# A change to a kernel

A Trainium2 kernel in raw Bass. Each change is traced through the code before it is run; then its result is given, and at the end why.

## The inputs

The reference program's inputs, by name, type and shape:

~~~text
x: float32 [2, 512, 256]
ctx_1024: float32 [2, 1024, 256]
mask_1x1xSxS2_ik0: int32 [1, 1, 512, 1024]
mask_BxSxS2_bk0: bool [2, 512, 1024]
L0_xattn_Wq: float32 [256, 256]
L0_xattn_bq: float32 [256]
L0_xattn_Wk: float32 [256, 256]
L0_xattn_bk: float32 [256]
L0_xattn_Wv: float32 [256, 256]
L0_xattn_bv: float32 [256]
L0_xattn_Wo: float32 [256, 256]
L0_xattn_bo: float32 [256]
L0_ffn_w_red: float32 [256, 16]
L0_ffn_wg: float32 [8, 16]
L0_ffn_W1: float32 [8, 256, 512]
L0_ffn_b1: float32 [8, 512]
L0_ffn_W2: float32 [8, 512, 256]
L0_ffn_b2: float32 [8, 256]
L1_xattn_Wq: float32 [256, 256]
L1_xattn_Wk: float32 [256, 256]
L1_xattn_Wv: float32 [256, 256]
L1_xattn_gq: float32 [256]
L1_xattn_bq: float32 [256]
L1_xattn_gk: float32 [256]
L1_xattn_bk: float32 [256]
L1_xattn_gv: float32 [256]
L1_xattn_bv: float32 [256]
L1_ffn_sg: float32 [704, 256]
L1_ffn_su: float32 [704, 256]
L1_ffn_sd: float32 [256, 704]
L1_ffn_rg: float32 [7, 704, 256]
L1_ffn_ru: float32 [7, 704, 256]
L1_ffn_rd: float32 [7, 256, 704]
L1_ffn_wr: float32 [7, 256]
L1_ffn_rb: float32 [7]
~~~

## The kernel

This version passes the check below. Parts that the changes do not touch are left out, as marked.

~~~python
from contextlib import ExitStack
import concourse.bass as bass
from concourse import mybir
F32 = mybir.dt.float32
BF16 = mybir.dt.bfloat16
I32 = mybir.dt.int32
U32 = mybir.dt.uint32
U8 = mybir.dt.uint8
ALU = mybir.AluOpType
ACT = mybir.ActivationFunctionType
AX = mybir.AxisListType.X
D = 256
H = 16
HD = 16
# ... lines 15 to 33 left out
NG = 4
ROW_MAX, ROW_MASK = HD + 1, HD + 3
C_COMPACT, C_MASK, C_MAX, C_GQ, C_BQ, C_GK, C_BK = range(7)
COLS = 7
MAGIC = float(0x5F3759DF)
CONSTS = 12
class Steps:
    def __init__(self, sem, n=0):
        self.sem, self.n = sem, n
# ... lines 43 to 47 left out
def build(nc, A, out):
    ctx = ExitStack()
    pe, dve, act, pool, sp = nc.tensor, nc.vector, nc.scalar, nc.gpsimd, nc.sync
    made = {}
    def sem(name):
        if name not in made:
            made[name] = ctx.enter_context(nc.semaphore(name))
        return made[name]
# ... lines 56 to 65 left out
    cols = sb("cols", [128, COLS, NG], F32)
    cb = sb("cb", [128, 4, NG], F32)
# ... lines 68 to 84 left out
    W = sb("W", [128, 8 * SLOT], F32)
    a0 = 4 * SLOT
    QT = W[:, a0:a0 + 4096].rearrange("p (g n) -> p g n", g=NG)
    KT = W[:, a0 + 4096:a0 + 6144].rearrange("p (g n) -> p g n", g=NG)
    PX = [PR[:, :].rearrange("p (i n) -> p i n", i=8), W[:, a0 + 6144:a0 + 10240].rearrange("p (i n) -> p i n", i=8)]
    NM = W[:, a0 + 10240:a0 + 11264].rearrange("p (i q n) -> p i q n", i=2, q=4)
    RB = [W[:, o:o + 2048].rearrange("p (t c) -> p t c", c=32 * H) for o in (a0 + 7168, a0 + 14336)]
    RW = W[:, a0 + 11264:a0 + 12288].rearrange("p (t c) -> p t c", c=D)
    CP = W[:, a0 + 6144:a0 + 9216].rearrange("p (i f n) -> p i f n", i=3, f=2)
    NV = W[:, a0 + 11264:a0 + 12288].rearrange("p (t c) -> p t c", c=D)
    mval0 = W[:, a0 + 11264:a0 + 11520]
    OB = W[:, a0 + 12288:a0 + 14336].rearrange("p (i q c) -> p i q c", i=2, c=D)
# ... lines 97 to 108 left out
    m1i = W[:, 13312:15360].bitcast(U8).rearrange("p (q n) -> p q n", q=8)
# ... lines 110 to 136 left out
    LG = sb("LG", [128, NT, 8], F32)
# ... lines 138 to 170 left out
    x_v = A["x"].rearrange("(t p) c -> p t c", p=128)
    xs1 = nc.dram_tensor("scratch_rows", [TILES1 * 128, ROW1], F32).ap()
    o_v = out[0:NB * S, :].rearrange("(t p) c -> p t c", p=128)
    ctx_v = A["ctxT"].rearrange("(k p) (b n) -> p k b n", p=128, b=NB)
# ... lines 175 to 181 left out
    LAYER0 = {"xn": 8, "xt": 4, "turned": 4, "kt": 48, "qt": 80, "q_ps": 4, "k_ps": 2, "masked": 16, "wp_0": 16, "wp_1": 16, "wp_2": 16, "bc": 32,
# ... lines 183 to 186 left out
    def at(l, name, n):
        return sem(name), l * LAYER0[name] + n
# ... lines 189 to 201 left out
        after = (["close1", "project1", "rows0_1", "x1_0", "q1_0"], ["rows1_1"])
# ... lines 203 to 228 left out
    for place, jobs in [(Q1_MADE, ["q1_1_0", "q1_1_1"])] + [(LATE_HEADS[g], [f"q1t1_{g}"]) for g in range(NG)]:
# ... lines 230 to 346 left out
        dve.wait_ge(sem(NORM_SEM[fast]), NORMS[fast][name])
    def settle_pool(p, ins):
        ins.then_inc(*p.up())
        pool.wait_ge(*p.now())
    def whole(steps):
        while True:
            try:
                next(steps)
            except StopIteration as end:
                return end.value
    def normal_dve(name, i, dst, src):
        c = COLUMN[name] + i
        return dve.tensor_scalar(dst, src, MV[:, c, 0:1], NW[:, 2, c:c + 1], ALU.subtract, ALU.mult)
    def normal_act(name, i, dst, src):
        c = COLUMN[name] + i
        return act.activation(dst, src, ACT.Identity, bias=NW[:, 4, c:c + 1], scale=NW[:, 2, c:c + 1])
    def load_proj(l, i):
        n = ("Wk", "Wv", "Wq", "Wo")[i]
        sp.dma_start(WP[:, i, :, :], A[f"L{l}_xattn_{n}" + "T" * (1 - l)].rearrange("(k p) n -> p k n", p=128)
                     ).then_inc(sem(f"wp_{i}"), 16)
    def load_rows(l):
        for i, n in enumerate(["bv", "bo"] if l == 0 else ["gv", "bv"]):
            sp.dma_start(BC[:, i, :], row_bc(A[f"L{l}_xattn_{n}"])).then_inc(sem("bc"), 16)
    def load0(e):
        o = e * EXP0
        sp.dma_start(W[:, o:o + 2 * F0].rearrange("p (k n) -> p k n", k=2),
                     A["L0_ffn_W1"][e].rearrange("(k p) n -> p k n", p=128)).then_inc(sem(f"w_{e}"), 16)
        sp.dma_start(W[:, o + 2 * F0:o + EXP0].rearrange("p (k n) -> p k n", n=D),
                     A["L0_ffn_W2"][e].rearrange("(k p) n -> p k n", p=128)).then_inc(sem(f"w_{e}"), 16)
    def load1(q, e):
        o = e * SLOT
        if e == 0:
            up = W[:, o:o + 4 * F1].rearrange("p (k n) -> p k n", k=2)
            q.dma_start(up, A["sguT"].rearrange("(k p) n -> p k n", p=128)).then_inc(sem("w_0"), 16)
        dn = W[:, o + 4 * F1:o + SLOT].rearrange("p (k n) -> p k n", n=D)
        d = A["sdT"] if e == 0 else A["rdT"][e - 1]
        q.dma_start(dn, d.rearrange("(k p) n -> p k n", p=128)).then_inc(sem(f"w_{e}"), 16)
    UPS = 3
    def up_weights(r):
        return (1 + r % UPS) * SLOT
    def load_up(r):
        if r >= UPS:
            sp.wait_ge(sem("up_x"), r - UPS + 1)
        e = sp.value_load(tei[0:1, r:r + 1], min_val=0, max_val=E1 - 1)
        o = up_weights(r)
        sp.dma_start(W[:, o:o + 4 * F1].rearrange("p (k n) -> p k n", k=2),
                     A["rguT"][bass.ds(e, 1), :, :].rearrange("a (k p) n -> p (a k) n", p=128)
                     ).then_inc(sem(f"up_w_{r % UPS}"), 16)
    def key_counts_half(bank, b, mu, hf):
        for q in range(4):
            m = pe.matmul(PS[:, bank, :], onesb[:, :], mu[:, b * 4 + q, hf * 512:(hf + 1) * 512],
                          start=(q == 0), stop=(q == 3))
        return m
    def key_counts_pe(b, mu):
        key_counts_half(6, b, mu, 0)
        return key_counts_half(7, b, mu, 1)
    def key_counts_dve(n, c):
        flat = PS[:, 6:8, :].rearrange("p a n -> p (a n)")
        dve.tensor_reduce(fsum[:, n:n + 1], flat[:, 0:3 * FK], AX, ALU.add).then_inc(sem("counted"), 1)
        dve.tensor_copy(c, flat[:, 3 * FK:SK]).then_inc(sem("counted"), 1)
    def key_counts_rest(v, n, c, u):
        some, left, both = fsum[:, n:n + 1], fsum[:, 4 + n:5 + n], fsum[:, 7:8]
        dve.tensor_scalar(u, c, -1.0, 512.0, ALU.mult, ALU.add).then_inc(*v.up())
        settle(v, dve.tensor_reduce(left, c, AX, ALU.add))
        yield
        settle(v, dve.tensor_tensor(u, u, c, ALU.mult))
        settle(v, dve.tensor_reduce(fsum[:, 3:4], u, AX, ALU.add))
        yield
        settle(v, dve.tensor_tensor(some, some, fsum[:, 3:4], ALU.add))
        settle(v, dve.tensor_scalar(some, some, 0.0, None, ALU.is_equal))
        yield
        settle(v, dve.tensor_scalar(left, left, 0.0, None, ALU.is_gt))
        settle(v, dve.tensor_tensor(some, some, left, ALU.mult))
        if n:
            settle(v, dve.tensor_tensor(both, both, some, ALU.mult))
        else:
            settle(v, dve.tensor_copy(both, some))
        if n == 2:
            dve.tensor_copy(flags[:, 0:1], both).then_inc(sem("flag"), 1)
    def mask_keys(g):
# ... lines 427 to 437 stand in the diff
        for i in range(2):
# ... lines 439 to 463 stand in the diff
        sp.dma_start(b1r, A["L0_ffn_b1"].rearrange("e (j n) -> (e j) n", n=128)).then_inc(sem("small2"), 16)
        sp.dma_start(wrT[:, :], A["L0_ffn_w_redT"]).then_inc(sem("small2"), 16)
        sp.dma_start(wr[:, :, :], A["L1_ffn_wrT"].rearrange("(k p) g -> p k g", p=128),
                     allow_slow_non_contiguous=True).then_inc(sem("small2"), 16)
        sp.dma_start(rbb[:, :], row_bc(A["L1_ffn_rb"])).then_inc(sem("small2"), 16)
    def pool_start():
        c = sem("consts")
        pool.memset(ident[:, :], 0.0).then_inc(c, 1)
        pool.memset(onesb[:, :], 1.0).then_inc(c, 1)
        pool.memset(upper[:, :], 1.0).then_inc(c, 1)
        pool.wait_ge(c, 3)
        pool.affine_select(out=ident[:, :], in_=ident[:, :], compare_op=ALU.not_equal, fill=1.0, base=0,
                           pattern=[[-1, 128]], channel_multiplier=1).then_inc(c, 1)
        pool.affine_select(out=upper[:, :], in_=upper[:, :], compare_op=ALU.is_gt, fill=0.0, base=0,
                           pattern=[[1, 128]], channel_multiplier=-1).then_inc(c, 1)
        for dst, pattern in ((iota_e, [[1, 16]]), (iota_j, [[128, 8]]), (iota_t, [[1, TILES1]])):
            pool.iota(dst[:, :], pattern=pattern, base=0, channel_multiplier=0,
                      allow_small_or_imprecise_dtypes=True).then_inc(c, 1)
        pool.memset(one8[:, :], 1.0).then_inc(c, 1)
        pool.memset(NM[:, :, :, :], 0.0).then_inc(c, 1)
        pool.memset(BSZ, 0.0).then_inc(c, 1)
        pool.wait_ge(c, CONSTS - 1)
        pool.memset(iota_j[:, 0:1], -1.0).then_inc(c, 1)
        pool.wait_ge(sem("col"), 16)
        kt = KT[:, :, :].rearrange("p g n -> p (g n)")
        pool.tensor_copy(kt, cols[:, C_MAX, 0:1].to_broadcast([128, NG * NB * FK])).then_inc(sem("consts"), 1)
        deviations_pool(pool_own, "x0_1", 4)
        pool.wait_ge(sem("small2"), 80)
        pool.tensor_tensor(wgq[:, :], wgT[:, :], wgT[:, :], ALU.mult).then_inc(sem("wg_sq"), 1)
        pool.wait_ge(sem("small"), 16)
        pool.tensor_copy(bsp[:, 0, :], bsf).then_inc(sem("bias_parts"), 1)
        for s in range(2):
            pool.wait_ge(sem("bias_parts"), 2 * s + 1)
            pool.tensor_tensor(bsf, bsf, bsp[:, s, :], ALU.subtract).then_inc(sem("bias_parts"), 1)
            pool.wait_ge(sem("bias_parts"), 2 * s + 2)
            pool.tensor_copy(bsp[:, s + 1, :], bsf).then_inc(sem("bias_parts"), 1)
        pool.wait_ge(sem("bias_parts"), 5)
        pool.dma_start(bd.rearrange("s e n -> e s n"), bsp).then_inc(sem("bd"), 16)
        pool.wait_ge(sem("bd"), 16)
        pool.wait_ge(c, CONSTS)
        pool.dma_start(BS[0:3, :], bd.rearrange("s e n -> s (e n)")).then_inc(sem("bs"), 16)
        pool.memset(RB[1], 0.0).then_inc(sem("pads"), 1)
        pool.wait_ge(sem("pads"), 1)
        pool.iota(RB[1][:, 0, R_TOKEN:R_TOKEN + 1].bitcast(I32), pattern=[[0, 1]], base=NB * S, channel_multiplier=1
                  ).then_inc(sem("pads"), 1)
    def act_start():
        act.dma_start(cols[:, :, :], A["cols"]).then_inc(sem("col"), 16)
# ... lines 511 to 519 stand in the diff
                           ).then_inc(sem("compact"), 1)
        act.wait_ge(sem("stats"), NORMS[True]["x0_0"])
        for i in (2, 3):
# ... lines 523 to 528 stand in the diff
        act.wait_ge(sem("stats"), NORMS[True]["x0_1"])
        for i in (2, 3):
            normal_act("x0_1", i, XN[:, 4 + i, :], X[:, 4 + i, :]).then_inc(sem("xn"), 1)
# ... lines 532 to 541 stand in the diff
        act.activation(CP[:, 1 + n // 2, f, :], PS[:, bank, :], ACT.Identity, bias=cb[:, 0, f:f + 1], scale=0.25
                       ).then_inc(sem("compact"), 1)
    def mask_cast(q0, q1):
        for q in range(q0, q1):
            act.activation(mu1[:, q, :], m1i[:, q, :], ACT.Copy).then_inc(sem("mu1"), 1)
    def load_keys0():
        act.dma_start(WP[:, 0, :, :], A["L0_xattn_WkT"].rearrange("(k p) n -> p k n", p=128)).then_inc(sem("wp_0"), 16)
        for b in range(NB):
            act.dma_start(CTf[:, :, b * FK:(b + 1) * FK], ctx_v[:, :, b, SK - FK:SK]).then_inc(sem("ct"), 16)
        act.dma_start(WP[:, 1, :, :], A["L0_xattn_WvT"].rearrange("(k p) n -> p k n", p=128)).then_inc(sem("wp_1"), 16)
        act.dma_start(WP[:, 2, :, :], A["L0_xattn_WqT"].rearrange("(k p) n -> p k n", p=128)).then_inc(sem("wp_2"), 16)
    def keys_out(g, bank):
        act.wait_ge(*at(1, "k_ps", g + 1))
        act.activation(KT[:, g, :], PS[:, bank, :], ACT.Identity, bias=cb[:, 3, g:g + 1], scale=cols[:, C_GK, g:g + 1]
                       ).then_inc(sem("kt"), 1)
    def queries_turned(b, g, bank):
        return act.activation(QT[:, g, 512 * b:512 * b + 512], PS[:, bank, :], ACT.Identity, bias=cb[:, 2, g:g + 1],
                              scale=cb[:, 1, g:g + 1])
    def queries_out(n, bank):
        act.wait_ge(*at(1, "q_ps", n + 1))
        return queries_turned(n // 4, n % 4, bank)
    def pe_start():
        def values_pair(j0):
            for j in (j0, j0 + 1):
                m = projected(4 + j // 2, j, 1, CTf, KCOLS[j])
            m.then_inc(sem("vals_ps"), 1)
        pe.wait_ge(sem("wp_0"), 16)
        pe.wait_ge(sem("ct"), 32)
        for f in range(2):
            projected_T(f, 0, f, CTf).then_inc(sem("k_ps"), 1)
        pe.wait_ge(*at(0, "wp_1", 16))
        values_pair(0)
        pe.wait_ge(sem("consts"), CONSTS)
        pe.wait_ge(*at(0, "xn", 4))
        for k in range(2):
            turn4(2 + k, [XN[:, j, :] for j in range(4)], k).then_inc(sem("turned"), 1)
        pe.wait_ge(*compact(0, 1))
        pe.wait_ge(sem("wp_2"), 16)
        pe.wait_ge(*at(0, "xt", 2))
        projected_T(0, 2, 0, XT[:, :, 0:512]).then_inc(sem("q_ps"), 1)
        pe.wait_ge(sem("mu0"), 2)
        key_counts_pe(0, mu0).then_inc(sem("count"), 1)
        projected_T(1, 2, 1, XT[:, :, 0:512]).then_inc(sem("q_ps"), 1)
        values_pair(2)
    def turn_second():
        pe.wait_ge(*at(0, "xn", 8))
        pe.wait_ge(sem("counted"), 3)
        for k, bank in ((0, 3), (1, 6)):
            turn4(bank, [XN[:, 4 + j, :] for j in range(4)], k).then_inc(sem("turned"), 1)
    def queries_second(f):
        if f == 0:
            pe.wait_ge(*at(0, "xt", 4))
        else:
            pe.wait_ge(sem("vals"), 2)
        projected_T(3 + f, 2, f, XT[:, :, 512:1024]).then_inc(sem("q_ps"), 1)
    def dve_start():
        v = own
        dve.wait_ge(sem("col"), 16)
        dve.tensor_scalar(cb[:, 1, :], cols[:, C_GQ, :], 0.25, None, ALU.mult).then_inc(*v.up())
        dve.tensor_scalar(cb[:, 2, :], cols[:, C_BQ, :], 0.25, None, ALU.mult).then_inc(*v.up())
        dve.tensor_tensor(cb[:, 3, :], cols[:, C_BK, :], cols[:, C_MAX, :], ALU.add).then_inc(*v.up())
        dve.wait_ge(*v.now())
        dve.tensor_tensor(cb[:, 2, :], cb[:, 2, :], cols[:, C_MASK, :], ALU.add).then_inc(*v.up())
        dve.tensor_scalar(cb[:, 0, :], cols[:, C_COMPACT, :], 0.25, None, ALU.mult).then_inc(sem("col_bias"), 1)
        settle(v, dve.memset(VR[:, 0:4 * VT], 1.0))
        settle(v, dve.memset(ones16[:, :], 1.0))
        dve.wait_ge(sem("x0"), 16)
        whole(statistics(v, "x0_0", [X[:, t, :] for t in range(4)]))
        for i in (0, 1):
            normal_dve("x0_0", i, XN[:, i, :], X[:, i, :]).then_inc(sem("xn"), 1)
        for i in range(2):
            dve.wait_ge(sem(f"m0_{i}"), 16)
            dve.tensor_scalar(mu0[:, 2 * i:2 * i + 2, :], m0i[:, 2 * i:2 * i + 2, :], 0.0, None, ALU.not_equal
                              ).then_inc(sem("mu0"), 1)
        dve.wait_ge(*at(0, "turned", 2))
        dve.tensor_copy(XT[:, 1, 0:512], PS[:, 3, :]).then_inc(sem("xt"), 1)
        dve.wait_ge(sem("x1"), 16)
        for t in range(4):
            dve.bn_stats(ST[:, COLUMN["x0_1"] + t, :], X[:, 4 + t, :]).then_inc(*v.up())
        dve.wait_ge(*v.now())
        for t in range(COLUMN["x0_1"], COLUMN["x0_1"] + 4):
            dve.bn_aggr(MV[:, t, :], ST[:, t, :]).then_inc(sem("aggregated"), 1)
        values(0)
        values(1)
        dve.wait_ge(sem("count"), 1)
        dve.tensor_scalar(mval0, PS[:, 7, FK:2 * FK], 0.0, -1.0e30, ALU.is_equal, ALU.mult).then_inc(sem("counted"), 1)
        key_counts_dve(0, mc[0][:, 0, :])
        dve.wait_ge(sem("stats"), NORMS[True]["x0_1"])
        dve.wait_ge(sem("aggregated"), 4)
        for i in (0, 1):
            normal_dve("x0_1", i, XN[:, 4 + i, :], X[:, 4 + i, :]).then_inc(sem("xn"), 1)
    def values(j):
        if j == 0:
            dve.wait_ge(*at(0, "bc", 32))
        dve.wait_ge(sem("vals_ps"), j // 2 + 1)
        dve.tensor_tensor(by_value(VV[:, j, :]), by_head(half(4 + j // 2, j)), by_head(BC[:, 0, :]), ALU.add
                          ).then_inc(sem("vals"), 1)
    def by_value(row):
        return row[:, 0:H * VW].rearrange("p (h v) -> p h v", v=VW)[:, :, 0:HD]
    def dve_wg():
        dve.wait_ge(*m_full("wg"))
        ps = PS[:, m_bank("wg"), :]
        dve.tensor_copy(b1c[:, :], ps[:, 24:56]).then_inc(sem("b1"), 1)
        dve.tensor_copy(wgs[:, :, :].rearrange("p a e -> p (a e)"), ps[:, 0:24]).then_inc(sem("m_free"), 1)
    def deviations_pool(p, name, n):
        c = slice(COLUMN[name], COLUMN[name] + 4)
        less, b, y, t, shift = (NW[:, i, c] for i in range(5))
        pool.wait_ge(sem("aggregated"), n)
        pool.tensor_scalar(less, MV[:, c, 0], -1.0, None, ALU.mult).then_inc(*p.up())
        settle_pool(p, pool.tensor_scalar(b, MV[:, c, 1], EPS, None, ALU.add))
        settle_pool(p, pool.tensor_scalar(y.bitcast(I32), b.bitcast(I32), -0.5, MAGIC, ALU.mult, ALU.add))
        for _ in range(3):
            settle_pool(p, pool.tensor_tensor(t, y, y, ALU.mult))
            settle_pool(p, pool.tensor_tensor(t, t, b, ALU.mult))
            settle_pool(p, pool.tensor_scalar(t, t, -0.5, 1.5, ALU.mult, ALU.add))
            settle_pool(p, pool.tensor_tensor(y, y, t, ALU.mult))
        pool.wait_ge(sem("stats"), NORMS[True][name] - 1)
        pool.tensor_tensor(shift, less, y, ALU.mult).then_inc(sem("stats"), 1)
    def early_pool():
        p = pool_own
        pool.wait_ge(*m_freed("wg"))
        y, t, a = (wgt[:, i, :] for i in range(3))
        settle_pool(p, pool.tensor_scalar(a, wgs[:, 2, :], 1e-8, None, ALU.max))
        settle_pool(p, pool.tensor_scalar(y.bitcast(I32), a.bitcast(I32), -0.5, MAGIC, ALU.mult, ALU.add))
        for _ in range(4):
            settle_pool(p, pool.tensor_tensor(t, y, y, ALU.mult))
            settle_pool(p, pool.tensor_tensor(t, t, a, ALU.mult))
            settle_pool(p, pool.tensor_scalar(t, t, -0.5, 1.5, ALU.mult, ALU.add))
            settle_pool(p, pool.tensor_tensor(y, y, t, ALU.mult))
        for k in range(2):
            pool.tensor_tensor(WGC[:, k, :], wgs[:, k, :], y, ALU.mult).then_inc(sem("wgc"), 1)
        pool.wait_ge(*at(0, "xn", 8))
        pool.wait_ge(*at(0, "bc", 32))
        for t in range(NT):
            pool.tensor_tensor(X[:, t, :], X[:, t, :], BC[:, 1, :], ALU.add).then_inc(sem("x_bo"), 1)
    def pe_scores(l, s, i):
# ... lines 678 to 681 left out
        if i == 0:
            if l == 0 and s:
                pe.wait_ge(*at(0, "qt", 48 if s < 4 else 80))
# ... lines 685 to 687 left out
        for q in range(2):
            c = 512 * b + 128 * (2 * (i // 4) + q)
            m = pe.matmul(PS[:, bank, q * FK:(q + 1) * FK], QT[r:r + 32, g, c:c + 128],
                          KT[r:r + 32, g, b * FK:(b + 1) * FK], start=True, stop=True)
        m.then_inc(sem("m_full"), 1)
    def pe_weights(l, s, k):
# ... lines 694 to 698 left out
        pe.matmul(PS[:, bank, :], KT[r:r + 32, g, b * FK + kb * 128:b * FK + (kb + 1) * 128],
                  QT[r:r + 32, g, 512 * b:512 * (b + 1)], start=True, stop=True).then_inc(sem("e_full"), 1)
    def pe_turn_max(l, s):
# ... lines 702 to 705 left out
        for q in range(4):
            m = pe.transpose(PS[:, 7, q * 128:(q + 1) * 128], NM[:, s % 2, q, :], ident[:, :])
# ... lines 708 to 756 left out
    def pe_beside(l, n, gap):
# ... lines 758 to 786 left out
        else:
# ... lines 788 to 795 left out
            for g in range(NG):
# ... lines 797 to 801 left out
    def pe_first():
        pe.wait_ge(*at(0, "kt", 48))
        pe.wait_ge(*at(0, "masked", 16))
        pe.wait_ge(*compact(1, 1))
# ... lines 806 to 816 left out
        pe.wait_ge(*compact(2, 1))
# ... lines 818 to 850 left out
    def dve_top(l, s, i):
# ... lines 852 to 854 left out
        dve.tensor_reduce(NM[:, s % 2, q:q + 2, c], PS[:, m_bank(use), :].rearrange("p (q n) -> p q n", q=2), AX, ALU.max
                          ).then_inc(sem("m_free"), 1)
    def dve_add_max(l, s):
        dve.wait_ge(*full(7, ("max", l, s)))
        qt = QT[:, s % 4, 512 * (s // 4):512 * (s // 4) + 512]
        freed(7, dve.tensor_tensor(qt, qt, PS[:, 7, :], ALU.add))
    def dve_divide(l, s, v):
# ... lines 862 to 865 left out
        dst = OB[:, b, :, 64 * g:64 * (g + 1)].rearrange("p q (j d) -> p q j d", d=HD)
        freed(7, dve.tensor_tensor(dst, o[:, :, :, 0:HD], bb(rlf[:, :, :], HD), ALU.mult))
# ... lines 868 to 983 left out
    def act_weights(l, s, k):
        use = ("weights", l, s, k)
        act.wait_ge(*e_full(use))
        if (l, s, k) == (0, 1, 0):
            act.wait_ge(*at(0, "qt", 80))
# ... lines 989 to 1028 left out
    def act_beside(l, n, gap):
        if l == 0:
            if n < 2 and gap in (0, 2):
                q = 4 + 2 * n + gap // 2
                mask_cast(q, q + 1)
# ... lines 1034 to 1037 left out
        else:
# ... lines 1039 to 1055 left out
            for g in range(NG):
# ... lines 1057 to 1138 left out
    def dve_general(l, v):
# ... lines 1140 to 1163 left out
        for b in range(NB):
# ... lines 1165 to 1168 left out
            for c in range(3):
                dst = KTg[:, :, c * 512:(c + 1) * 512] if c < 2 else QTg
                gi, scale = (0, 1.0) if c < 2 else (1, 0.25)
                if l == 0:
                    for fb in range(2):
                        turn()
                        dve.tensor_scalar(dst[:, fb, :], PS[:, fb, :], col[:, gi, fb:fb + 1], scale, ALU.add, ALU.mult
                                          ).then_inc(answered, 1)
                else:
# ... lines 1178 to 1180 left out
                    for k in range(2):
                        settle(v, dve.tensor_scalar(dst[:, k, :], PS[:, k, :], col[:, 2 * gi, k:k + 1],
                                                    col[:, 2 * gi + 1, k:k + 1], ALU.mult, ALU.add))
                        m = dve.tensor_scalar(dst[:, k, :], dst[:, k, :], scale, None, ALU.mult)
# ... lines 1185 to 1241 left out
    def act_general(l):
        batch, blocks = general_turns(l)
        for b in range(NB):
            for qb in range(4):
                for h in range(H):
                    act.wait_ge(*at(l, "g_answered", b * batch + blocks[qb] + 2 * h + 1))
                    act.activation(SMg, SMg, ACT.Exp, bias=nmx[:, :]).then_inc(sem("g_exp"), 1)
    def sp_general(l):
        batch, blocks = general_turns(l)
        for i, n in enumerate(["bk", "bq"] if l == 0 else ["gk", "bk", "gq", "bq"]):
            sp.dma_start(col[:, i, :], A[f"L{l}_xattn_{n}"].rearrange("(k p) -> p k", p=128),
                         allow_slow_non_contiguous=True).then_inc(sem("g_col"), 16)
        for i, n in ((0, "Wk"), (2, "Wq")) if l == 0 else ((0, "Wk"), (1, "Wv"), (2, "Wq")):
            sp.dma_start(WP[:, i, :, :], A[f"L{l}_xattn_{n}" + "T" * (1 - l)].rearrange("(k p) n -> p k n", p=128)
                         ).then_inc(sem("g_wp"), 16)
        if l == 1:
            for i, n in enumerate(["gv", "bv"]):
                sp.dma_start(BC[:, i, :], row_bc(A[f"L1_xattn_{n}"])).then_inc(sem("g1_bc"), 16)
        for b in range(NB):
# ... lines 1261 to 1264 left out
            for qb in range(4):
                sp.wait_ge(*at(l, "g_mb", 4 * b + qb + 1))
                if l == 0:
                    sp.dma_start(MIg, A["mask0"][qb * 128:(qb + 1) * 128, :]).then_inc(sem("g_mask"), 16)
                else:
                    sp.dma_start(MUg, A["mask1"][b, qb * 128:(qb + 1) * 128, :]).then_inc(sem("g_mask"), 16)
# ... lines 1271 to 1293 left out
    def choose_experts(v, u):
        l, t0, nt, n, bank = ROUTINGS[u]
        ts = slice(t0, t0 + nt)
        lg, m1, m2 = LG[:, ts, 0:n], rs[:, 0, ts], rs[:, 1, ts]
        r2, idx = yield from first_max(v, u, lg, m1)
        if l == 0:
            dve.tensor_tensor(OHb[:, 0, ts, :], r2, idx, ALU.is_equal).then_inc(sem("onehot"), 1)
            dve.tensor_tensor(lg, lg, bb(m1, n), ALU.subtract).then_inc(sem("lg"), 1)
# ... lines 1302 to 1312 left out
        dve.tensor_tensor(rs[:, 3, :], m2, m1, ALU.subtract).then_inc(sem("lg"), 1)
# ... lines 1314 to 1476 left out
    def ffn0_act(tiles, beside):
# ... lines 1478 to 1483 left out
        for i in tiles:
# ... lines 1485 to 1487 left out
            for j in range(NJ0):
                c = (i % E0) * NJ0 + j
                act.activation(HT0[:, i % 2, j, :], PS[:, up_bank(i), j * 128:(j + 1) * 128], ACT.Gelu, bias=b1c[:, c:c + 1]
# ... lines 1491 to 1695 left out
    def fast_pe():
# ... lines 1697 to 1716 left out
        def mid(i):
# ... lines 1718 to 1726 left out
            elif i == 15:
                claim(7, "q1t0_2")
                filled(7, turned_heads(7, RB[0], 2))
                pe.wait_ge(*at(1, "qt", 1))
                turned_heads(5, RB[0], 3).then_inc(sem("q_ps"), 1)
        def first_maxima(i, part):
            if (i, part) == (15, "up"):
                pe.wait_ge(*at(1, "qt", 1))
# ... lines 1735 to 1745 left out
        def beside(i):
# ... lines 1747 to 1751 left out
            elif 7 <= i < 11:
# ... lines 1753 to 1755 left out
                else:
                    pe.wait_ge(*at(1, "kt", i - 7))
# ... lines 1758 to 1772 left out
        pe.wait_ge(*at(1, "qt", 2))
# ... lines 1774 to 1781 left out
    def again_pe():
# ... lines 1783 to 1791 left out
        for g in range(NG):
            turned_heads((5, 2, 0, 1)[g], RB[0], g).then_inc(sem("again_turned"), 1)
        pe.wait_ge(sem("again_xt"), 2 + NG)
        for n in range(12):
            g, i = n // 8, n % 8
            pe.wait_ge(sem("again_xt"), 2 + NG + n + (n > 9))
            if n == 10:
                for q in range(4):
                    m = pe.transpose(PS[:, 7, q * 128:(q + 1) * 128], NM[:, 0, q, :], ident[:, :])
                m.then_inc(sem("again_turned"), 1)
                pe.wait_ge(sem("again_xt"), 2 + NG + n + 1)
            r = 32 * (i % 4)
            for q in range(2):
                c = 128 * (2 * (i // 4) + q)
                m = pe.matmul(PS[:, 0, q * FK:(q + 1) * FK], QT[r:r + 32, g, c:c + 128], KT[r:r + 32, g, 0:FK],
                              start=True, stop=True)
            m.then_inc(sem("again_turned"), 1)
        pe.wait_ge(sem("again_xt"), 2 + NG + 13)
# ... lines 1810 to 1834 left out
    def fast_dve():
# ... lines 1836 to 1859 left out
        def beside(i):
# ... lines 1861 to 1888 left out
            elif i == 10:
                for n in range(3):
                    dve.wait_ge(*at(1, "kt", n + 1))
# ... lines 1892 to 1906 left out
            elif i == 14:
                dve.wait_ge(*at(1, "kt", 4))
# ... lines 1909 to 1913 left out
    def again_dve(v):
# ... lines 1915 to 1926 left out
        dve.wait_ge(sem("again_xt"), 2 + NG)
        turns = 2 + NG
        for n in range(12):
            g, i = n // 8, n % 8
            if n == 10:
                turns += 1
                dve.wait_ge(sem("again_turned"), turns)
                qt = QT[:, 0, 0:512]
                dve.tensor_tensor(qt, qt, PS[:, 7, :], ALU.add).then_inc(sem("again_xt"), 1)
# ... lines 1936 to 1938 left out
            dve.tensor_reduce(NM[:, g, q:q + 2, c], PS[:, 0, :].rearrange("p (q n) -> p q n", q=2), AX, ALU.max
# ... lines 1940 to 1977 left out
    def fast_act():
# ... lines 1979 to 1987 left out
        def beside(i):
# ... lines 1989 to 2012 left out
            elif i == 14:
                queries_out(0, 5).then_inc(sem("qt"), 1)
                act.wait_ge(*full(6, "q1t0_1"))
                freed(6, queries_turned(0, 1, 6))
            elif i == 15:
# ... lines 2018 to 2020 left out
                queries_turned(0, 3, 5).then_inc(sem("qt"), 1)
# ... lines 2022 to 2026 left out
    def again_act():
# ... lines 2028 to 2039 left out
        for g in range(NG):
# ... lines 2041 to 2145 left out
    def general_dve():
# ... lines 2147 to 2153 left out
        dve.wait_ge(*at(0, "qt", 80))
# ... lines 2155 to 2244 left out
    def tiles1(n):
# ... lines 2246 to 2265 left out
        def act_way():
            def take_y(r):
# ... lines 2268 to 2271 left out
                act.activation(YO[:, r % 2, :], PS[:, 6, 0:D], ACT.Identity, scale=slots[:, r, 1:2]).then_inc(sem("y1_out"), 1)
# ... lines 2273 to 2350 left out
def column_constants(i, np):
    def spread(x):
        c = np.zeros((NG, 4, 32), np.float32)
        c[:, :, 0:HD] = x
        return c.reshape(NG, 128).T
    def row(r, x):
        c = np.zeros((NG, 4, 32), np.float32)
        c[:, :, r] = x
        return c.reshape(NG, 128).T
    def vector(n):
        return spread(np.asarray(i[n]).reshape(NG, 4, HD))
    compact = np.concatenate([np.asarray(i[n], np.float32).reshape(2, 128) for n in ("L0_xattn_bq", "L0_xattn_bk")]).T
    kinds = [compact, row(ROW_MASK, 1.0), row(ROW_MAX, -1.0), vector("L1_xattn_gq"), vector("L1_xattn_bq"), vector("L1_xattn_gk"),
             vector("L1_xattn_bk")]
    return np.ascontiguousarray(np.stack(kinds, 1))
def laid_out(i, np):
    c = np.ascontiguousarray
    a = {
# ... lines 2369 to 2371 left out
        "mask1": c(i["mask_BxSxS2_bk0"]),
# ... lines 2373 to 2389 left out
    a["cols"] = column_constants(i, np)
    return a
def kernel(**inputs):
# ... lines 2393 to 2397 left out
    aps = {n: nc.dram_tensor("in_" + n, v.shape, mybir.dt.from_np(v.dtype), kind="ExternalInput").ap()
           for n, v in arrays.items()}
    out = nc.dram_tensor("out", [NB * S + 128, D], F32, kind="ExternalOutput").ap()
# ... lines 2401 to 2403 left out
~~~

## The check

Each version is built for the chip and then run in the instruction-level simulator with its race detector on. The run must end, and the outputs must be finite and agree with the reference within bounds. A version can fail by a data race, a semaphore race, a deadlock, NaN or inf, wrong values, a read of memory that it has not written, or a refusal by the build. The simulator fills memory that was never written with NaN and refuses most reads of bytes that still belong to an earlier tile.

## Change 1, to the kernel above

~~~diff
--- before.py
+++ after.py
@@ -427,11 +427,11 @@
         kt = KT[:, g, :].rearrange("p (b n) -> p b n", b=NB)
         dve.scalar_tensor_tensor(kt, masked1[:, :, :], cols[:, C_MASK, 0:1], kt, ALU.mult, ALU.add).then_inc(sem("masked"), 1)
     def compact(kind, f):
-        return sem("compact"), NG + 2 * kind + f + 1
-    def spread(dst, kind, r, f=None):
+        return sem("compact"), (2, 6, 8)[kind] + f + 1
+    def spread(q, dst, kind, r, f=None):
         if f is None:
-            return sp.dma_start(dst[0:128:2, r::2, :], CP[64 * r:64 * r + 64, kind, :, :])
-        return sp.dma_start(dst[0:128:2, 2 * f + r, :], CP[64 * r:64 * r + 64, kind, f, :])
+            return q.dma_start(dst[0:128:2, r::2, :], CP[64 * r:64 * r + 64, kind, :, :])
+        return q.dma_start(dst[0:128:2, 2 * f + r, :], CP[64 * r:64 * r + 64, kind, f, :])
     def sp_start():
         sp.dma_start(X[:, 0:4, :], x_v[:, 0:4, :]).then_inc(sem("x0"), 16)
         mask0 = A["mask0"].rearrange("(q p) n -> p q n", p=128)
@@ -439,25 +439,21 @@
             sp.dma_start(m0i[:, 2 * i:2 * i + 2, :], mask0[:, 2 * i:2 * i + 2, :]).then_inc(sem(f"m0_{i}"), 16)
         sp.dma_start(X[:, 4:8, :], x_v[:, 4:8, :]).then_inc(sem("x1"), 16)
         load_rows(0)
-        small_loads()
-        sp.wait_ge(sem("consts"), CONSTS + 1)
-        sp.wait_ge(*compact(0, 1))
-        for r in range(2):
-            spread(KT, 0, r).then_inc(sem("kt"), 16)
+        sp.dma_start(m1i, A["mask1"].rearrange("b (q p) n -> p (b q) n", p=128)).then_inc(sem("m1"), 16)
         sp.wait_ge(*compact(1, 0))
-        spread(QT[:, :, 0:512], 1, 0, 0).then_inc(sem("kt"), 16)
-        spread(QT[:, :, 0:512], 1, 1, 0).then_inc(sem("qt"), 16)
+        spread(sp, QT[:, :, 0:512], 1, 0, 0).then_inc(sem("kt"), 16)
+        spread(sp, QT[:, :, 0:512], 1, 1, 0).then_inc(sem("qt"), 16)
         sp.wait_ge(sem("counted"), 1)
         sp.dma_start(KT[ROW_MASK:128:32, :, :].rearrange("p g (b n) -> p (g b) n", n=FK),
                      mval0[0:4, :].unsqueeze(1).to_broadcast([4, NG * NB, FK])).then_inc(sem("masked"), 16)
         sp.wait_ge(*compact(1, 1))
         for r in range(2):
-            spread(QT[:, :, 0:512], 1, r, 1).then_inc(sem("qt"), 16)
-        sp.dma_start(m1i, A["mask1"].rearrange("b (q p) n -> p (b q) n", p=128)).then_inc(sem("m1"), 16)
+            spread(sp, QT[:, :, 0:512], 1, r, 1).then_inc(sem("qt"), 16)
+        small_loads()
         load_proj(0, 3)
         sp.wait_ge(*compact(2, 1))
         for r in range(2):
-            spread(QT[:, :, 512:1024], 2, r).then_inc(sem("qt"), 16)
+            spread(sp, QT[:, :, 512:1024], 2, r).then_inc(sem("qt"), 16)
     def small_loads():
         sp.dma_start(wgT[:, :], A["L0_ffn_wgT"]).then_inc(sem("small2"), 16)
         sp.dma_start(bsf, A["L0_ffn_b2"]).then_inc(sem("small"), 16)
@@ -511,9 +507,8 @@
         load_keys0()
         act.wait_ge(sem("consts"), 10)
         act.wait_ge(sem("col"), 16)
-        zeros = NM[:, :, :, :].rearrange("p i q n -> p (i q n)")
-        for g in range(NG):
-            act.activation(QT[:, g, :], zeros, ACT.Identity, bias=cols[:, C_MASK, 0:1]).then_inc(sem("compact"), 1)
+        preset_queries(0)
+        preset_queries(1)
         for f in range(2):
             act.wait_ge(*at(0, "k_ps", f + 1))
             act.activation(CP[:, 0, f, :], PS[:, f, :], ACT.Identity, bias=cols[:, C_COMPACT, 2 + f:3 + f]
@@ -523,6 +518,12 @@
             normal_act("x0_0", i, XN[:, i, :], X[:, i, :]).then_inc(sem("xn"), 1)
         act.wait_ge(*at(0, "turned", 1))
         act.activation(XT[:, 0, 0:512], PS[:, 2, :], ACT.Copy).then_inc(sem("xt"), 1)
+        act.wait_ge(*compact(0, 1))
+        act.wait_ge(sem("consts"), CONSTS + 1)
+        for r in range(2):
+            spread(act, KT, 0, r).then_inc(sem("kt"), 16)
+        preset_queries(2)
+        preset_queries(3)
         act.wait_ge(sem("col_bias"), 1)
         for f in range(2):
             queries_compact(f, f)
@@ -532,10 +533,12 @@
         act.wait_ge(*at(0, "turned", 3))
         act.activation(XT[:, 0, 512:1024], PS[:, 3, :], ACT.Copy).then_inc(sem("xt"), 1)
         act.wait_ge(sem("m1"), 16)
-        mask_cast(0, 2)
         for f in range(2):
             queries_compact(2 + f, 3 + f)
-            mask_cast(2 + f, 3 + f)
+            mask_cast(2 * f, 2 * f + 2)
+    def preset_queries(g):
+        zeros = NM[:, :, :, :].rearrange("p i q n -> p (i q n)")
+        act.activation(QT[:, g, :], zeros, ACT.Identity, bias=cols[:, C_MASK, 0:1]).then_inc(sem("compact"), 1)
     def queries_compact(n, bank):
         act.wait_ge(*at(0, "q_ps", n + 1))
         f = n % 2
~~~

### Trace

1. The hunks, in order.
- `compact`: the offset `NG + 2 * kind` (4, 6, 8) becomes `(2, 6, 8)[kind]`; semaphore `compact`.
- `spread` takes a queue `q`; access patterns on `CP`, `KT`, `QT` unchanged.
- `sp_start`: the `m1i` load moves up behind `load_rows(0)`; `small_loads()` moves down behind the `compact(1, 1)` spreads; the waits `consts >= CONSTS + 1` and `compact(0, 1)` and the two `KT` spreads leave SP. Touches `m1`, `small`, `small2`, `kt`, `masked`.
- `act_start`: only presets 0 and 1 of `QT` stay at the top.
- `act_start`: the two waits and two `KT` spreads now stand on ACT, followed by presets 2 and 3.
- `mask_cast` calls regrouped; `preset_queries` added.

2. Does `compact` still count right? ACT increments: presets 0, 1 give 1, 2; `CP[:, 0, f]` give 3, 4; presets 2, 3 give 5, 6; `queries_compact(0, 0)`, `(1, 1)` give 7, 8; `(2, 3)`, `(3, 4)` give 9, 10. The waits: `compact(0, 1)` = 2+1+1 = 4, `compact(1, 0)` = 7, `compact(1, 1)` = 8, `compact(2, 1)` = 10. Each matches its writer. All increments come from ACT activations, and the Trainium skill, PSUM — Partial Sum Buffer, gives the ScalarE queue as strict FIFO with engine-attached increments firing on completion. PE's `pe.wait_ge(*compact(0, 1))` before it rewrites bank 0 still means both reads of banks 0 and 1 are done.

3. Are presets 2 and 3 ordered before other writers of `QT`? SP's first spread into `QT` waits for value 7, above 5 and 6. `QT[:, 2f + r]` with f = 1 is written after value 8. The preset input `NM` is zeroed by the tenth `consts` increment and covered by `consts >= 10`. PE reads `QT` after `pe_first` waits `compact(1, 1)`, and `dve_top` rewrites `NM` only after those scores, so the zeros are read first.

4. The `KT` spreads on ACT. They read `CP[:, 0]`, written by ACT itself; `act.wait_ge(*compact(0, 1))` closes that. They overwrite bytes that Pool fills with `pool.tensor_copy(kt, cols[:, C_MAX, 0:1]...)`. The `consts` count: 3 memsets, 2 selects (5), 3 iotas (8), `one8`, `NM`, `BSZ` (11), `iota_j` (12), the fill (13). `act.wait_ge(sem("consts"), CONSTS + 1)` is 13. A plain SBUF to SBUF copy on the ACT queue is legal. `kt` still receives 16+16 from these and 16 from `spread(sp, QT[:, :, 0:512], 1, 0, 0)`: 48, the value `pe_first` waits for, which only all three give.

5. The wait removed from SP also guarded the mask-row DMA into `KT[ROW_MASK:128:32, :, :]`, which overwrites the Pool fill. Is it still behind the fill? SP waits `compact(1, 0)` = 7 first. Increments 5 to 7 are issued by ACT after its wait on `consts >= 13`, so the order holds through ACT. Against the ACT spreads: `ROW_MASK` = 19, so partitions 19, 51, 83, 115, all odd; the spreads write `dst[0:128:2, ...]`, even partitions. No byte is shared.

6. The early `m1i` load. `m1i` is `W[:, 13312:15360]`: 2048 floats, 8192 bytes, 8 rows of 1024. It is now issued with no wait before it. Who else touches those columns at the start? `KT`, `QT`, `NM`, `CP` are placed from `a0 = 4 * SLOT`. The largest printed view ends at `a0 + 16384`, inside `8 * SLOT`, so `SLOT >= 4096` and `a0 >= 16384`. Every `a0` view lies above column 15360. The places of `m0i`, `mu0`, `b1r`, `bsf`, `bsp`, `BSZ` (lines 97 to 136) are left out; an overlap with them cannot be tested. The only reader shown, `mask_cast`, follows `act.wait_ge(sem("m1"), 16)`, met by this one DMA.

7. The late `small_loads()`. Consumers: `pool.wait_ge(sem("small2"), 80)` (five loads: `wgT`, `b1r`, `wrT`, `wr`, `rbb`) and `small >= 16`. Can SP's earlier waits depend on what Pool does after them? SP needs `compact` 7 and 8 and `counted >= 1`. Value 7 needs `col_bias`, `q_ps` 1, which needs `xt` 2 and `compact` 4; ACT's `xt` increment precedes its new waits. `consts` 13 needs only `col`. `counted` needs `count`, and DVE's `values(0)`, `values(1)` need `bc` 32 (`load_rows(0)`, still early) and `vals_ps` 1. Value 8 needs `q_ps` 2; whether the `x0_1` statistics wait lies before it or not, `deviations_pool(pool_own, "x0_1", 4)` precedes the `small2` wait and needs only `aggregated` 4 and `stats` 1. No cycle appears. After the loads SP waits for value 10, which needs `m1`, `turned` 3 and `q_ps` 3, 4; `turn_second` and `queries_second` wait on `xn`, `counted`, `xt`, `vals`, none from Pool's late part. Where PE issues the "wg" matmuls is left out; if they precede these, they wait on loads already issued before SP's wait for 10.

8. Do the delayed loads overwrite something live? Their targets are written later than before, by the same DMAs. `pool.memset(RB[1], 0.0)` also moves later, into `a0 + 14336` onward, which no other printed view covers; `BS[0:3, :]` follows `consts >= 12`. The printed readers of `wgT` and `bsf` keep their waits; readers of `wr`, `rbb`, `wrT`, `b1r` are left out.

9. `mask_cast`. Before: rows 0, 1, then 2, then 3. After: f = 0 casts rows 0, 1 and f = 1 casts rows 2, 3. Four `mu1` increments in the same order, under the same `m1` wait; `act_beside` goes on with rows 4 to 7. Rows 0 and 1 are written one activation later. Formerly the `m1` wait also implied SP's waits (`counted >= 1`, `compact` 8); could `mu1` overwrite bytes still read, such as `mu0`? The casts now follow `q_ps` 3, and PE issues that after `turn_second`, which waits `counted >= 3`; `turned >= 3` stands before them as well. That is a stronger condition than the lost one.

10. Could ACT's new waits stall the chain? Value 4 is its own earlier increment; `consts` 13 needs the `cols` DMA, issued first in `act_start`. Both are met without PE or DVE.

11. Weighing. The counts of `compact`, `kt`, `qt` (16 + 32 + 32 = 80) and `mu1` agree with their waits, and no wait cycle was found. The riskiest new access among the printed lines is the mask-row DMA into `KT` without its direct wait on the Pool fill; `sp.wait_ge(*compact(1, 0))` together with `act.wait_ge(sem("consts"), CONSTS + 1)` closes it. The remaining doubt is the unguarded `m1i` load against views whose places are left out, which would show as a data race. On the printed lines the version should pass.

Verdict before the run: it passes the check (chance of passing: 70 in 100).

### Result

The version failed with a semaphore race.

~~~text
SemaphoreRace: SP (I-947) increments semaphore 122:qt from 48 to 64 and is not ordered after PE (I-131)'s wait for it >= 48, which can be met by SP (I-933) (incremented it to 16), SP (I-937) (incremented it to 32), SP (I-938) (incremented it to 48) and also by SP (I-937) (incremented it to 32), SP (I-938) (incremented it to 48) and this update: on hardware the wait may pass after either.
~~~

## Trying a fix

The message says that PE's wait `qt >= 48` (I-131) should count SP's I-933, I-937 and I-938, but SP's fourth increment, I-947, may take the place of I-933. Those are the three 16-counts of the first-half `QT` spreads; I-947 is the first spread after `compact(2, 1)`. That wait proves no DMA landed. Likely, the old `m1i` load behind the three spreads supplied the order: its completion on all engines, then ACT's `m1 >= 16`, then `compact` 9 and 10. Change 1 moved that load ahead of them. A repair must order the fourth increment after the first three. SP waiting for its own `qt >= 48` there does so and keeps the early load. The ACT and SP shares of `kt` are all counted by `kt >= 48`, so they need no such wait.

~~~diff
--- before.py
+++ after.py
@@ -453,4 +453,5 @@
         load_proj(0, 3)
         sp.wait_ge(*compact(2, 1))
+        sp.wait_ge(sem("qt"), 48)
         for r in range(2):
             spread(sp, QT[:, :, 512:1024], 2, r).then_inc(sem("qt"), 16)
~~~

At the new wait only three `qt` increments have been issued, so 48 means all three landed. I-947 and the spread after it then come after every increment that PE's wait counted, and the total stays 80. The wait needs only SP's own earlier DMAs, so it adds no cycle. The remaining risk is a second fault hidden so far, such as the early `m1i` load meeting a view in left-out lines, or another order that the old load position carried. Chance of passing: 82 in 100.

The patched version passed the check.

The patched version passed, so SP's new wait orders the later increments; it was not run on a chip. It cures the fault and keeps the early `m1i` load; the last two spreads no longer overlap the first three counted on `qt`. ACT could wait for the same value before `queries_compact(2, 3)` instead (not run). "A repair must order the fourth increment after the first three" is too strict: an order after PE's wait would also do. "That wait proves no DMA landed" is too wide: `compact` 10 still follows `m1 >= 16`, but covers none of `qt`.

## Why change 1 failed

An increment that a wait did not count is safe when it comes after the wait, or after the increments that the wait counted. That is the rule of semaphore waits that the check applies. The Trainium skill, DMA: Bandwidth & Descriptors, says that an engine's semaphore write lands after its earlier writes; this is what let a later load, likely on all 16 engines, vouch for the spreads before it. By the same page a chip could read stale `QT` (not run).

The trace in hindsight. Step 9 came closest: "Formerly the `m1` wait also implied SP's waits". It tested the loss only for `mu1`, and missed that the wait also stood for the DMAs issued on SP before the `m1i` load. "That is a stronger condition than the lost one" holds for the two SP waits that step 9 names, but `q_ps` 3 and `counted >= 3` do not imply `qt` = 48.

Step 6 treated the move only as a possible overlap. Step 11 took a right total of `qt` to be enough and looked for the risk in the mask-row DMA, and no step visited the printed wait `48 if s < 4 else 80`. In step 10, "Both are met without PE or DVE" is too wide, though harmless: `compact` 4 follows ACT's wait for `k_ps` 2, which PE makes, but ACT has passed that wait before it reaches the new ones. Following `sp.wait_ge(*compact(2, 1))` backward for anything that implies completed `qt` spreads would have found, on the printed lines, only the `m1` wait.

The doubt of step 11, the unguarded early `m1i` load, stands in the patched version too, and the simulator accepts it.

To carry over. When a DMA is moved earlier on its queue, list what a wait on its semaphore used to imply about the DMAs issued before it. For each semaphore fed by several DMAs and waited on below its total, check that each later increment is ordered after that wait or after the increments that it counted.
